# A change to a kernel

A Trainium2 kernel in raw Bass. Each change is traced through the code before it is run; then its result is given, and at the end why.

## The inputs

From the reference program:

~~~python
kernel_name = 'mk_prb_d1_jaxref_r4_607e33'
_drawn_inputs = setup_inputs
def setup_inputs(seed: int=0):
    np.random.seed(seed)
    _w = jnp.asarray
    def _L0_attn_setup():
        import jax, jax.numpy as jnp
        import numpy as np
        EMBED_DIM = 256
        NUM_HEADS = 16
        HEAD_DIM = EMBED_DIM // NUM_HEADS
        SCALING = HEAD_DIM ** (-0.5)
        key = jax.random.key(seed)
        k1, k2, k3, k4, k5 = jax.random.split(key, 5)
        B, S, E, H = (2, 512, EMBED_DIM, NUM_HEADS)
        x = jax.random.normal(k1, (B, S, E), dtype=jnp.float32)
        W_A = jax.random.normal(k2, (H, E), dtype=jnp.float32) * E ** (-0.5)
        W_V = jax.random.normal(k3, (E, E), dtype=jnp.float32) * E ** (-0.5)
        W_O = jax.random.normal(k4, (E, E), dtype=jnp.float32) * E ** (-0.5)
        b_O = jax.random.normal(k5, (E,), dtype=jnp.float32) * 0.01
        return {'x': x, 'W_A': W_A, 'W_V': W_V, 'W_O': W_O, 'b_O': b_O}
    _L0_attn_in = _L0_attn_setup()
    def _L0_ffn_setup():
        import jax, jax.numpy as jnp
        import numpy as np
        B, S, D, E, K = (4, 512, 256, 8, 2)
        H = 4 * D
        key = jax.random.key(seed)
        k0, k1, k2, k3 = jax.random.split(key, 4)
        x = jax.random.normal(k0, (B, S, D), dtype=jnp.float32)
        router_w = jax.random.normal(k1, (E, D), dtype=jnp.float32) * 0.02
        w1 = jax.random.normal(k2, (E, H, D), dtype=jnp.float32) * 0.02
        w2 = jax.random.normal(k3, (E, D, H), dtype=jnp.float32) * 0.02
        return {'x': x, 'router_w': router_w, 'w1': w1, 'w2': w2}
    _L0_ffn_in = _L0_ffn_setup()
    _d = {'L0_attn_x': _L0_attn_in['x'], 'L0_attn_W_A': _L0_attn_in['W_A'], 'L0_attn_W_V': _L0_attn_in['W_V'], 'L0_attn_W_O': _L0_attn_in['W_O'], 'L0_attn_b_O': _L0_attn_in['b_O'], 'L0_ffn_router_w': _L0_ffn_in['router_w'], 'L0_ffn_w1': _L0_ffn_in['w1'], 'L0_ffn_w2': _L0_ffn_in['w2']}
    _x0 = _d['L0_attn_x']
    _d['L0_attn_x'] = jax.random.normal(jax.random.fold_in(jax.random.key(seed), 1), (4, 1024, 256), dtype=_x0.dtype)
    del _x0
    return _d
def setup_inputs(seed=0):
    import zlib
    import numpy as np
    out = dict(_drawn_inputs(seed))
    spreads = {}
    factors = {'L0_attn_W_A': 2.862, 'L0_attn_b_O': 5.825}
    for name, (base, spread) in spreads.items():
        noise = np.random.default_rng([zlib.crc32(name.encode()), seed]).standard_normal(out[name].shape)
        drawn = base * np.exp(spread * noise) if base else spread * noise
        out[name] = jnp.asarray(drawn.astype(out[name].dtype))
    for name, factor in factors.items():
        out[name] = (out[name] * factor).astype(out[name].dtype)
    return out
~~~

## The kernel

This version passes the check below. Parts that the changes do not touch are left out, as marked.

~~~python
import itertools
from contextlib import ExitStack
import concourse.bass as bass
from concourse import mybir
F32 = mybir.dt.float32
F16 = mybir.dt.float16
BF16 = mybir.dt.bfloat16
I32 = mybir.dt.int32
U32 = mybir.dt.uint32
ALU = mybir.AluOpType
ACT = mybir.ActivationFunctionType
AX = mybir.AxisListType
P = 128
B, S, D = 4, 1024, 256
NH, HD = 16, 16
NE, H = 8, 1024
TOK = B * S
NT = TOK // P
NJ = S // P
KD = D // P
KH = H // P
NP = 32
TS = 256
NTILE = (2 * TOK) // TS + NE - 2
NCOL = NTILE * TS // P
ROW = D + NE
PADROWS = 2 * P
NZ = S + P
HG = NH // NJ
NU = B * NJ
SH = 5
LATE = NU - NJ
MAYBE = 2 * TOK // TS
MIX = MAYBE - 1
FAR = 99.0
PC = 2
PIECE = 1024
NPIECE = NE * 4
PRE = 4
KB = 16
NBLK = 2 * NT // KB
NPAIR = NT // 2
NWARM = 40
BIG = 1e30
SCALE = float(HD) ** -0.5
EPS = 1e-5
C_ID, C_S, C_PAD = 0, P, P + NTILE + 1
C_KEY, C_E = C_PAD + NCOL, C_PAD + NCOL + NE
C_F = C_E + NE
C_UT, C_ONE, C_NI = 0, P, 2 * P
C_B = 3 * P
C_TOK, C_IR = 0, 4 * NT
C_H = C_IR + P
def build(nc, x, wlz, wvT, woT, b_o, w1T, w2T, const_f, const_b, const_h, zeros, out):
    x_g = x.rearrange("(b t p) d -> t p b d", p=P, t=NJ)
    x_cp = x.rearrange("(b a r) d -> b a (r d)", a=P, b=B)
    out_b = out[0:TOK, :].rearrange("(b a r) d -> b a (r d)", a=P, b=B)
    out_pair = out[0:TOK, :].rearrange("(g t p) d -> g p t d", p=P, t=2)
    w1_v = w1T.rearrange("e (k p) h -> e k p h", p=P)
    w2_v = w2T.rearrange("e (f c p) d -> e f p c d", p=P, f=2)
    with ExitStack() as ctx:
        xn_dram = nc.dram_tensor("xn_table", [TOK + PADROWS, ROW], F32).ap()
        z_dram = nc.dram_tensor("z_reversed", [B, NJ, HG, 2, NZ], BF16).ap()
        xn_g = xn_dram[0:TOK, :].rearrange("(b t p) d -> t p b d", p=P, t=NJ)
        xn_w8 = xn_dram[0:TOK, :].rearrange("(b t p) d -> p t b d", p=P, t=NJ)
        cursor = [16512]
        def sb(name, shape, dt, zone=None):
            size = 4 if dt in (F32, I32, U32) else 2
            for n in shape[1:]:
                size *= n
            c = cursor if zone is None else zone
            t = nc.alloc_sbuf_tensor_at(name, shape, dt, offset=c[0])
            c[0] += (size + 31) // 32 * 32
            return t
        w1_at = cursor[0]
        w1s = sb("w1s", [P, NE, 2, KD, H], BF16)
        w2_at = cursor[0]
        w2s = sb("w2s", [P, NE, KH, 2 * D], BF16)
        EXP = 2 * KD * H * 2
        xnT = sb("xnT", [P, NPAIR, 2 * D], F32, [w1_at + 4 * EXP])
        vlast = sb("v_last", [P, 2, NH, NJ, HD], BF16, [w2_at + 7 * EXP])
        ch = sb("const_h", [P, C_H], F16, [w1_at + 2 * EXP])
        xw = sb("x_normed", [P, NT, D], F32, [w2_at + 3 * EXP])
        xs1 = sb("x_sorted1", [P, 2, ROW], F32, [w2_at + 6 * EXP])
        zone = [w2_at + 3 * EXP]
        ohr = sb("onehot_r", [P, 2, KB, P], F16, zone)
        oha = sb("onehot_a", [P, 2, KB, NCOL], F16, zone)
        ohv = sb("onehot_v", [P, 2, KB, NCOL], F16, zone)
        ge = sb("tile_ge", [P, 2, NTILE + 1, NE], F32, zone)
        idf = sb("list_f", [P, 2, NCOL], F32, zone)
        stage = [sb(f"w_stage{i}", [P, PIECE], F32, [at + half * EXP // 2])
                 for i, (at, half) in enumerate(itertools.product((w2_at + 2 * EXP, w1_at + 3 * EXP), range(2)))]
        stage.append(sb("w_stage4", [P, PIECE], F32))
        xs2 = sb("x_sorted2", [P, 2, 2, ROW], F32, [cursor[0]])
        tz = sb("toeplitz", [P, 2, HG, 2, S], BF16)
        zone = [cursor[0]]
        vs = sb("v_split", [P, 3, 2, NH, NJ, HD], BF16)
        av = sb("attn_conv", [P, 3, 2, NH * HD, NJ // 2], F32, zone)
        assert zone[0] == cursor[0]
        zone = [cursor[0]]
        at = sb("attn_rows", [P, 4, D], F32, zone)
        y = sb("y", [P, 2, D], F32, zone)
        bo = sb("b_o", [P, D], F32, zone)
        xs = sb("x_sorted", [P, 2, ROW], F32, zone)
        xh = sb("x_halves", [P, 2, 2, D], BF16, zone)
        wo = sb("w_o", [P, KD, D], F32, zone)
        xT = sb("xT_split", [P, 2, 2, KD, TS], BF16, zone)
        act = sb("gelu", [P, 2, 2 * TS], F32, zone)
        gh = sb("gelu_hi", [P, KH, TS], BF16, zone)
        gl_at = zone[0]
        gl = sb("gelu_lo", [P, KH, TS], BF16, zone)
        main_end = zone[0]
        zone = [cursor[0]]
        zhl = sb("z_split", [P, 2, NZ], BF16, zone)
        ez = sb("z_exp", [P, S], F32, zone)
        prob = sb("prob", [P, NT, NE], F32, zone)
        t8 = sb("route_t8", [P, NT, NE], F32, zone)
        prod = sb("rank_of", [P, NT, 2, NE], F32, [zone[0]])
        q8 = sb("route_q8", [P, NT, NE], F32, zone)
        cnt = sb("route_cnt", [P, NT, NE], F32, zone)
        oh = sb("onehot", [P, NT, 2, NE], F32, zone)
        rank = sb("rank", [P, NE, NT], F32, zone)
        posf = sb("pos_f", [P, NT, 2], F32, zone)
        posi = sb("pos_i", [P, NT, 2], I32, zone)
        c32 = sb("cols32", [P, 4, NT], F32, zone)
        first_e = sb("not_first_expert", [P, NT, NE], BF16, zone)
        first_t = sb("not_first_tile", [P, NE, NT], BF16, zone)
        both = sb("mask", [P, NE, NT], BF16, zone)
        prefix = sb("mask_prefix", [P, NE, NT], BF16, zone)
        colA = sb("place_col", [P, 2 * NT, 2], F16, zone)
        colR = sb("place_row", [P, 2 * NT, 2], F16, zone)
        colL = sb("column_label", [P, NTILE, 2], F16, zone)
        lab = sb("tile_label", [P, 2, NTILE + 1], F32, zone)
        last = sb("last_tile", [P, 2, NE], F32, zone)
        ends = sb("mixed_end", [P, 4], F32, zone)
        assert zone[0] <= gl_at, (zone[0], gl_at)
        zone = [gl_at]
        wcat = sb("w_cat", [P, KD, NP], F32, zone)
        wv = sb("w_v", [P, KD, D], F32, zone)
        cb = sb("const_b", [P, C_B], BF16, zone)
        st = sb("stats", [P, NJ, 6], F32, zone)
        e64 = sb("expert_pairs", [P, 3, NE, NE], F32, zone)
        cursor[0] = max(main_end, zone[0])
        aoT = sb("attn_outT", [P, 2, KD, P], F32)
        cf = sb("const_f", [P, C_F], F32)
        mv = sb("mean_var", [P, NT, 2], F32)
        std = sb("std", [P, NT], F32)
        rstd = sb("rstd", [P, NT], F32)
        nmr = sb("minus_mean_rstd", [P, NT], F32)
        zst = sb("z_stats", [P, 8], F32)
        eps = sb("eps", [P, 1], F32)
        warm = sb("warm", [P, 1], F32)
        e8 = sb("per_expert", [P, 8, NE], F32)
        e8i = sb("per_expert_i", [P, 3, NE], I32)
        teoh = sb("tile_onehot", [P, NTILE + 1, NE], BF16)
        tef = sb("tile_place_f", [P, NTILE + 2], F32)
        tei = sb("tile_place", [P, NTILE + 2], I32)
        idt = sb("list", [P, NCOL], U32)
        cv = sb("conv_lo", [P, NJ, HG * HD], F32)
        g8 = sb("gate8", [P, 2, NE], F32)
        gate = sb("gate", [P, 3, 2], F32)
        assert cursor[0] <= nc.sbuf_usable_end, (cursor[0], nc.sbuf_usable_end)
        bank = [ctx.enter_context(nc.psum_tensor(f"bank{i}", [P, 512], F32)) for i in range(4)]
        psz = ctx.enter_context(nc.psum_tensor("bank45", [P, 2, 512], F32))
        bank6 = ctx.enter_context(nc.psum_tensor("bank6", [P, 512], F32))
        bank7 = ctx.enter_context(nc.psum_tensor("bank7", [P, 512], F32))
        ps_t = (bank[0], bank[1], bank6, bank7)
        ps_lg = (bank[2], bank[0])
        ps_v = 3 * [bank[3], bank[1], bank6, bank7, bank[0]] + [bank[1]]
        ps_cnt = bank[2][:, 0:2 * NE]
        ps_list = bank[2][:, P:P + NCOL]
        ps_h = [bank[0], bank[1], bank[2], bank[0]]
        ps_c = bank[3][:, :].rearrange("p (l i c) -> p l i c", l=2, c=HG * HD)
        ps_x = bank6
        ps_ot, ps_o = ([b[:, h * D:(h + 1) * D] for b in (bank7, bank[3])] for h in range(2))
        ident = cf[:, C_ID:C_ID + P]
        def sems(text):
            return [ctx.enter_context(nc.semaphore(n)) for n in text.split()]
        cf_in, cb_in, ch_in, wcat_in, wv_in, wo_in, pads_out, x_out, xn_out, z_out, w8_out = sems(
            "cf_in cb_in ch_in wcat_in wv_in wo_in pads_out x_out xn_out z_out w8_out")
        x_in = sems(" ".join(f"x_in{g}" for g in range(NJ)))
        stage_in = sems(" ".join(f"stage_in{g}" for g in range(PRE + 1)))
        T_in = sems("T_in0 T_in1")
        g2_in = sems("g2_in0 g2_in1")
        x0_in, = sems("x0_in")
        ylo_done, = sems("ylo_done")
        psum_done, = sems("psum_done")
        xT_in = sems("xT_in0 xT_in1")
        acc_out, = sems("acc_out")
        consts_done, zpad_done, stats_done, aggr_done, std_done, rstd_done, coef_done, xn_done, xnp_done = sems(
            "consts_done zpad_done stats_done aggr_done std_done rstd_done coef_done xn_done xnp_done")
        tp_done, evac_done, lg_done, lgT_done, lgt_done, lgread_done, whi_done, wlo_done = sems(
            "tp_done evac_done lg_done lgT_done lgt_done lgread_done whi_done wlo_done")
        vmm_done, vhi_done, vneg_done, vlo_done = sems("vmm_done vhi_done vneg_done vlo_done")
        zmax_done, zneg_done, zexp_done, zrec_done, zhi_done, zsplit_done = sems(
            "zmax_done zneg_done zexp_done zrec_done zhi_done zsplit_done")
        route, rsub_done, route_exp, mask_done, gates_done, cnt_done, order_done = sems(
            "route rsub_done route_exp mask_done gates_done cnt_done order_done")
        starts_done, label, labels_done = sems("starts_done label labels_done")
        cols_done, ohv_done, rows_done, listmm_done, list_done, tiles_done = sems(
            "cols_done ohv_done rows_done listmm_done list_done tiles_done")
        g_in, g1_in, xtp_done, xhi_done, xlo_done, g1_done, gelu_done, glo_done, g2_done, y_done = sems(
            "g_in g1_in xtp_done xhi_done xlo_done g1_done gelu_done glo_done g2_done y_done")
        g8_done, gate_done, conv_done, convlo_done, aoevac_done, aotp_done, aoT_done, wo_done, at_done = sems(
            "g8_done gate_done conv_done convlo_done aoevac_done aotp_done aoT_done wo_done at_done")
        def by_act(t):
            return t % B < (2 if t // B in (0, NJ - 1) else 1)
        def normed_wait(eng, n):
            act_has = sum(by_act(t) for t in range(n))
            eng.wait_ge(xn_done, act_has)
            if n > act_has:
                eng.wait_ge(xnp_done, n - act_has)
        def w_piece(place, q):
            if q < 2:
                return w1s[:, place, 0, q], w1s[:, place, 1, q], lambda s: s[:, :]
            half = w2s[:, place, (q - 2) * KH // 2:(q - 1) * KH // 2]
            return half[:, :, 0:D], half[:, :, D:2 * D], lambda s: s[:, :].rearrange("p (c d) -> p c d", d=D)
        def v_place(b):
            return vlast if b == B - 1 else vs[:, b]
        def acc_before(n):
            return 2 * n + sum(u % 2 for m in range(n) for u in proj_at(m))
        def conv_at(n):
            if n < 5:
                return [PC + 2 * n - 2, PC + 2 * n - 1] if n > 0 else []
            return [n + SH] if n + SH < NU else []
        def proj_at(n):
            if n < 5:
                return [0, 1] if n == 4 else []
            late = LATE + 3
            if n < late:
                return [n - 3]
            u = LATE + 2 * (n - late)
            return [u, u + 1] if u < NU else []
        def rows_of(n):
            if n > MAYBE:
                return xs2[:, n % 2]
            return xs1 if n == 1 else xs
        def rows_wait(eng, n):
            if n > MAYBE:
                eng.wait_ge(g2_in[n % 2], 32 * ((n - MAYBE + 1) // 2))
            elif n == 1:
                eng.wait_ge(g1_in, 32)
            else:
                eng.wait_ge(g_in, 32 * max(n, 1))
        def added_in(u):
            return next(n for n in range(MAYBE) if u // 2 * 2 + 1 in proj_at(n))
        def out_place(u):
            return u % 2 if u >= LATE else 0
        def for_tiles(eng, run, landed=None):
            def units(n):
                run(n, [divmod(u, NJ) for u in conv_at(n)], [divmod(u, NJ) for u in proj_at(n)])
            for n in range(MAYBE):
                units(n)
            eng.wait_ge(tiles_done, 1)
            used = eng.value_load(tei[0:1, NTILE + 1:NTILE + 2], min_val=2 * TOK // TS, max_val=NTILE)
            with ExitStack() as nest:
# ... lines 257 to 265 left out
        def _(sp):
            def x_load(g):
                sp.dma_start(xw[:, B * g:B * (g + 1), :], x_g[g]).then_inc(x_in[g], 16)
# ... lines 269 to 276 left out
            sp.dma_start(cb[:, :], const_b).then_inc(cb_in, 16)
            sp.dma_start(ch[:, :], const_h).then_inc(ch_in, 16)
            for g in range(NJ):
                normed_wait(sp, B * (g + 1))
# ... lines 281 to 283 left out
            def load_piece(c):
                e = sp.value_load(e8i[0:1, 2, c // 4:c // 4 + 1], min_val=0, max_val=NE - 1)
                if c > PRE:
                    sp.wait_ge(wlo_done, c)
                _hi, _lo, view = w_piece(c // 4, c % 4)
                src = w1_v[e, c % 4] if c % 4 < 2 else w2_v[e, c % 4 - 2]
                sp.dma_start(view(stage[min(c, PRE)]), src).then_inc(stage_in[min(c, PRE)], 16)
            def toeplitz(u):
                src = z_dram[u // NJ, u % NJ]
                src = bass.AP(src.tensor, src.offset, [[1, P], [NZ, HG * 2], [1, S]])
                sp.dma_start(tz[:, u % 2].rearrange("p h l s -> p (h l) s"), src).then_inc(T_in[u % 2], 16)
            def x_turn(n):
                sp.wait_ge(xlo_done, n + 1)
                sp.wait_ge(g1_done, 4 * (n - 1))
                for m in range(2):
                    sp.dma_start(xT[:, n % 2, :, :, m * P:(m + 1) * P].rearrange("p l k n -> p (l k) n"),
                                 xh[:, m].rearrange("p l d -> p (l d)"), transpose=True).then_inc(xT_in[n % 2], 16)
                if n >= MAYBE:
                    sp.wait_ge(xT_in[n % 2], 32 * (n // 2))
# ... lines 303 to 312 left out
            load_piece(PRE)
            sp.wait_ge(list_done, 1)
            sp.dma_start(wo[:, :, :], woT.rearrange("(k p) n -> p k n", p=P)).then_inc(wo_in, 16)
            sp.dma_start(bo[:, :], b_o.partition_broadcast(P)).then_inc(wo_in, 16)
            def reload(u):
                if u + 2 < NU:
                    sp.wait_ge(conv_done, u + 1)
                    toeplitz(u + 2)
            for u in range(PC):
                reload(u)
            for n in range(MAYBE):
# ... lines 324 to 327 left out
                x_turn(n + 2)
            sp.wait_ge(tiles_done, 1)
            used = sp.value_load(tei[0:1, NTILE + 1:NTILE + 2], min_val=2 * TOK // TS, max_val=NTILE)
            with ExitStack() as nest:
# ... lines 332 to 335 left out
        def _(pool):
            nc.gpsimd.memset(zhl[:, :, S:NZ], 0.0).then_inc(zpad_done, 1)
            def norm(t):
                nc.gpsimd.tensor_scalar(xw[:, t, :], xw[:, t, :], rstd[:, t:t + 1], nmr[:, t:t + 1], ALU.mult,
                                        ALU.add).then_inc(xnp_done, 1)
            for g in range(NJ):
# ... lines 342 to 348 left out
            def gather(n):
                for m in range(2):
                    nc.gpsimd.indirect_dma_start(
                        out=rows_of(n)[:, m, :], out_offset=None, in_=xn_dram[:, :],
                        in_offset=bass.IndirectOffsetOnAxis(ap=idt[:, 2 * n + m:2 * n + m + 1], axis=0),
                    ).then_inc(g2_in[n % 2] if n > MAYBE else g1_in if n == 1 else g_in, 16)
# ... lines 355 to 385 left out
            def landed(n):
                pool.wait_ge(acc_out, 16 * acc_before(n + 1))
                if n + 3 < NTILE:
                    rows_wait(pool, n + 3)
            def add_rows(n, b, j):
                pool.wait_ge(at_done, NJ * b + j + 1)
                pool.wait_ge(acc_out, 16 * (acc_before(n) + 2))
                k = (j - 1) % 4
                nc.gpsimd.dma_start(out_pair[(NJ // 2) * b + j // 2], at[:, k:k + 2, :],
                                    accum_op=ALU.add).then_inc(acc_out, 16)
            done = [0]
            def step(ins):
                done[0] += 1
                ins.then_inc(label, 1)
                pool.wait_ge(label, done[0])
            def labels():
                pool.wait_ge(starts_done, 1)
                step(nc.gpsimd.tensor_tensor(ends[:, 2:3], ends[:, 0:1], ends[:, 1:2], ALU.add))
                step(nc.gpsimd.tensor_scalar(ends[:, 2:3], ends[:, 2:3], 0.5, FAR, ALU.is_lt, ALU.mult))
                step(nc.gpsimd.tensor_tensor(ends[:, 3:4], ends[:, 0:1], ends[:, 2:3], ALU.add))
                step(nc.gpsimd.tensor_tensor(ends[:, 2:3], ends[:, 2:3], ends[:, 1:2], ALU.subtract))
# ... lines 407 to 412 left out
                for m in range(2):
                    step(nc.gpsimd.tensor_scalar(colL[:, :, m], lab[:, 0, 0:NTILE], 2.0, float(m - 2), ALU.mult, ALU.add))
                nc.gpsimd.tensor_scalar(colL[:, MIX, 1:2], ends[:, 3:4], 2.0, -2.0, ALU.mult, ALU.add
                                        ).then_inc(labels_done, 1)
            pool.wait_ge(mask_done, 1)
            pool.wait_ge(route_exp, 1)
            step(nc.gpsimd.tensor_tensor(t8[:, :, :], both[:, :, :].rearrange("p e t -> p t e"), prob[:, :, :],
                                         ALU.mult))
            pool.wait_ge(psum_done, 1)
            nc.gpsimd.tensor_tensor(t8[:, :, :], t8[:, :, :], c32[:, 3, :].unsqueeze(2).to_broadcast([P, NT, NE]),
                                    ALU.mult).then_inc(gates_done, 1)
            labels()
            pool.wait_ge(gates_done, 1)
# ... lines 426 to 430 left out
            pool.wait_ge(z_out, 16 * B)
            pool.wait_ge(list_done, 1)
            gather(0)
            gather(1)
# ... lines 435 to 438 left out
            def std_of(g):
                a.wait_ge(aggr_done, B * (g + 1))
                nc.scalar.activation(std[:, B * g:B * (g + 1)], mv[:, B * g:B * (g + 1), 1], ACT.Sqrt,
                                     bias=eps[:, :]).then_inc(std_done, 1)
            def norm(t):
                if t % B == 0:
                    a.wait_ge(coef_done, t // B + 1)
                nc.scalar.activation(xw[:, t, :], xw[:, t, :], ACT.Identity, bias=nmr[:, t:t + 1],
                                     scale=rstd[:, t:t + 1]).then_inc(xn_done, 1)
            def turned_in(i):
                a.wait_ge(tp_done, i + 1)
                nc.scalar.activation(xnT[:, i, :], ps_t[i % 4][:, :], ACT.Copy).then_inc(evac_done, 1)
            def logits_out(h):
                a.wait_ge(lg_done, NJ // 2 * (h + 1))
                nc.scalar.activation(ez[:, h * S // 2:(h + 1) * S // 2], psz[:, h, :], ACT.Copy).then_inc(lgT_done, 1)
            def v_hi(i):
                a.wait_ge(vmm_done, i + 1)
                b, j = i // 4, 2 * (i % 4)
                nc.scalar.activation(v_place(b)[:, 0, :, j:j + 2, :].rearrange("p h j d -> p j h d"),
                                     ps_v[i].rearrange("p (j h d) -> p j h d", j=2, h=NH),
                                     ACT.Copy).then_inc(vhi_done, 1)
            def v_lo(i):
                a.wait_ge(vneg_done, i + 1)
                b, j = i // 4, 2 * (i % 4)
                nc.scalar.activation(v_place(b)[:, 1, :, j:j + 2, :].rearrange("p h j d -> p j h d"),
                                     ps_v[i].rearrange("p (j h d) -> p j h d", j=2, h=NH),
                                     ACT.Copy).then_inc(vlo_done, 1)
            def split_hi(n, place, q):
                hi, _lo, view = w_piece(place, q)
                if n < 0:
                    a.wait_ge(stage_in[n + PRE], 16)
                    s = stage[n + PRE]
                else:
                    a.wait_ge(stage_in[PRE], 16 * (n + 1))
                    s = stage[PRE]
                nc.scalar.activation(hi, view(s), ACT.Copy).then_inc(whi_done, 1)
            def evacuate(u):
                a.wait_ge(conv_done, u + 1)
                nc.scalar.activation(cv[:, :, :], ps_c[:, 1], ACT.Copy).then_inc(convlo_done, 1)
            def x_hi(n):
                if n < 2:
                    a.wait_ge(xtp_done, n + 1)
                    nc.scalar.activation(xT[:, n, 0].rearrange("p k n -> p (k n)"), ps_x[:, :],
                                         ACT.Copy).then_inc(xhi_done, 1)
                else:
                    rows_wait(a, n)
                    if n > 2:
                        a.wait_ge(xT_in[(n - 1) % 2], 32 * ((n - 1) // 2))
                    nc.scalar.activation(xh[:, :, 0, :], rows_of(n)[:, :, 0:D], ACT.Copy).then_inc(xhi_done, 1)
# ... lines 488 to 528 left out
            def turned(b, j):
                a.wait_ge(aotp_done, NJ * b + j + 1)
                o = out_place(NJ * b + j)
                nc.scalar.activation(aoT[:, o, :, ::-1], ps_ot[o].rearrange("p (k n) -> p k n", k=KD),
                                     ACT.Copy).then_inc(aoT_done, 1)
# ... lines 534 to 560 left out
        def _(pe):
            def turn(i):
                normed_wait(pe, 2 * i + 2)
                if i >= 4:
                    pe.wait_ge(evac_done, i - 3)
                for t in range(2):
                    for k in range(KD):
                        ins = nc.tensor.transpose(ps_t[i % 4][:, (2 * t + k) * P:(2 * t + k + 1) * P],
                                                  xw[:, 2 * i + t, k * P:(k + 1) * P], ident)
                ins.then_inc(tp_done, 1)
            def logits(g):
                pe.wait_ge(evac_done, 2 * g + 2)
                for k in range(KD):
                    for b in range(B):
                        ins = nc.tensor.matmul(psz[NP * b:NP * (b + 1), g // 4, g % 4 * P:(g % 4 + 1) * P],
                                               wcat[:, k, :],
                                               xnT[:, 2 * g + b // 2, (2 * (b % 2) + k) * P:(2 * (b % 2) + k + 1) * P],
                                               start=(k == 0), stop=(k == KD - 1), skip_group_check=True)
                ins.then_inc(lg_done, 1)
            def logits_turn(h):
                pe.wait_ge(lgT_done, h + 1)
                for j in range(NJ // 2):
                    ins = nc.tensor.transpose(ps_lg[h][:, j * P:(j + 1) * P],
                                              ez[:, (h * NJ // 2 + j) * P:(h * NJ // 2 + j + 1) * P], ident)
                ins.then_inc(lgt_done, 1)
            def values(i, halves=(0, 1)):
                b, j = i // 4, 2 * (i % 4)
# ... lines 588 to 591 left out
                for h in halves:
                    t = B * (j + h) + b
                    for k in range(KD):
                        ins = nc.tensor.matmul(ps_v[i][:, h * D:(h + 1) * D],
                                               xnT[:, t // 2, (2 * (t % 2) + k) * P:(2 * (t % 2) + k + 1) * P],
                                               wv[:, k, :], start=(h + k == 0), stop=False,
                                               skip_group_check=True)
                if 1 in halves:
                    ins.then_inc(vmm_done, 1)
            def minus_hi(i):
                b, j = i // 4, 2 * (i % 4)
                pe.wait_ge(vhi_done, i + 1)
                nc.tensor.matmul(ps_v[i].rearrange("p (j h d) -> p j h d", j=2, h=NH), cb[:, C_NI:C_NI + P],
                                 v_place(b)[:, 0, :, j:j + 2, :].rearrange("p h j d -> p j h d"),
                                 start=False, stop=True, skip_group_check=True).then_inc(vneg_done, 1)
            def counts():
                pe.wait_ge(mask_done, 1)
                nc.tensor.matmul(ps_cnt[:, 0:NE], cb[:, C_ONE:C_ONE + P], prefix[:, :, NT - 1],
                                 start=True, stop=True, skip_group_check=True)
                nc.tensor.matmul(ps_cnt[:, NE:2 * NE], cb[:, C_UT:C_UT + P], prefix[:, :, NT - 1],
                                 start=True, stop=True, skip_group_check=True).then_inc(cnt_done, 1)
            def list_block(u):
                pe.wait_ge(rows_done, u + 1)
                pe.wait_ge(ohv_done, u + 1)
                for k in range(KB):
                    ins = nc.tensor.matmul(ps_list, ohr[:, u % 2, k], ohv[:, u % 2, k],
                                           start=(u == 0 and k == 0), stop=(u == NBLK - 1 and k == KB - 1),
                                           skip_group_check=True)
                ins.then_inc(listmm_done, 1)
            def x_turn(n):
                rows_wait(pe, n)
                if n > 0:
                    pe.wait_ge(xlo_done, n)
                for k in range(KD):
                    for m in range(2):
                        ins = nc.tensor.transpose(ps_x[:, k * TS + m * P:k * TS + (m + 1) * P],
                                                  rows_of(n)[:, m, k * P:(k + 1) * P], ident)
                ins.then_inc(xtp_done, 1)
            def convolve(u, b, j):
                pe.wait_ge(T_in[j % 2], 16 * (NJ // 2 * b + j // 2) + 16)
# ... lines 632 to 634 left out
                for h in range(HG):
                    for k in range(NJ):
                        t = slice((NJ - 1 - k) * P, (NJ - k) * P)
                        c = slice(h * HD, (h + 1) * HD)
                        nc.tensor.matmul(ps_c[:, :, k:NJ, c], tz[:, j % 2, h, 0, t],
                                         v[:, :, HG * j + h, 0:NJ - k, :].rearrange("p l j d -> p l (j d)"),
                                         start=(k == 0), stop=False, skip_group_check=True)
                        ins = nc.tensor.matmul(ps_c[:, 0, k:NJ, c], tz[:, j % 2, h, 1, t],
                                               v[:, 0, HG * j + h, 0:NJ - k, :],
                                               start=False, stop=(k == NJ - 1), skip_group_check=True)
                ins.then_inc(conv_done, 1)
            def busy(count):
                pe.wait_ge(consts_done, 5)
                for _ in range(count):
                    nc.tensor.matmul(psz[:, 0, 0:D], first_t[:, :, :].rearrange("p e t -> p (e t)")[:, 0:P],
                                     first_e[:, :, :].rearrange("p t e -> p (t e)"), start=True, stop=True,
                                     skip_group_check=True)
# ... lines 652 to 683 left out
            def turn_out(b, j):
                if j == 0:
                    pe.wait_ge(aoevac_done, NJ * b + NJ)
                u = NJ * b + j
                if u > 0:
                    pe.wait_ge(at_done, u if u <= LATE else u - 1)
                for c in range(KD):
                    ins = nc.tensor.transpose(ps_ot[out_place(u)][:, c * P:(c + 1) * P],
                                              av[:, b % (B - 1), j // 4, c * P:(c + 1) * P, j % 4], ident)
                ins.then_inc(aotp_done, 1)
            def project_out(b, j):
                pe.wait_ge(aoT_done, NJ * b + j + 1)
                o = out_place(NJ * b + j)
                for c in range(KD):
                    ins = nc.tensor.matmul(ps_o[o], aoT[:, o, c, :], wo[:, c, :], start=(c == 0), stop=(c == KD - 1))
                ins.then_inc(wo_done, 1)
            def tile(n, convs, projs):
                e = pe.value_load(tei[0:1, n:n + 1], min_val=0, max_val=NE - 1)
# ... lines 702 to 709 left out
                for q in range(4):
# ... lines 711 to 714 left out
                    for c in (2 * q, 2 * q + 1):
                        o = ps_h[q][:, (c % 2) * TS:(c % 2 + 1) * TS]
                        for m in range(2 if n == MIX else 1):
                            rows = slice(m * P, (m + 1) * P) if n == MIX else slice(0, TS)
                            for k in range(KD):
                                for wl, xl in ((0, 0), (0, 1), (1, 0)):
                                    ins = nc.tensor.matmul(o[:, rows], w1s[:, half[m], wl, k, c * P:(c + 1) * P],
                                                           xT[:, n % 2, xl, k, rows],
                                                           start=(k == 0 and wl + xl == 0),
                                                           stop=(k == KD - 1 and wl == 1))
                    ins.then_inc(g1_done, 1)
                    if q == 1 and len(convs) == 2:
                        convolve(NJ * convs[0][0] + convs[0][1], *convs[0])
# ... lines 728 to 741 left out
                for m in range(2):
                    if n > 0:
                        pe.wait_ge(y_done, 2 * n + m - 1)
                    for c in range(KH):
# ... lines 746 to 748 left out
                        nc.tensor.matmul(psz[:, m, :], hi, w2s[:, half[m], c, :], start=(c == 0), stop=False,
                                         skip_group_check=True)
                        ins = nc.tensor.matmul(psz[:, m, 0:D], lo, w2s[:, half[m], c, 0:D], start=False,
                                               stop=(c == KH - 1), skip_group_check=True)
                    ins.then_inc(g2_done, 1)
                    if m == 0:
                        for p in projs[1:] if convs else projs:
# ... lines 756 to 758 left out
            pe.wait_ge(vlo_done, NPAIR)
            pe.wait_ge(tiles_done, 1)
            for_tiles(pe, tile)
        @block.vector
        def _(v):
# ... lines 764 to 768 left out
            def stats(t):
                if t == 0:
                    v.wait_ge(x0_in, 16)
                elif t % B == 0 or t == 2:
                    v.wait_ge(x_in[t // B], 16)
                nc.vector.bn_stats(st[:, t % NJ, :], xw[:, t, :]).then_inc(stats_done, 1)
            def aggr(t):
                v.wait_ge(stats_done, t + 1)
                nc.vector.bn_aggr(mv[:, t, :], st[:, t % NJ, :]).then_inc(aggr_done, 1)
            def coefs(g):
                lo, hi = B * g, B * (g + 1)
                v.wait_ge(std_done, g + 1)
                nc.vector.reciprocal(rstd[:, lo:hi], std[:, lo:hi]).then_inc(rstd_done, 1)
                v.wait_ge(rstd_done, g + 1)
                nc.vector.scalar_tensor_tensor(nmr[:, lo:hi], mv[:, lo:hi, 0], -1.0, rstd[:, lo:hi],
                                               ALU.mult, ALU.mult).then_inc(coef_done, 1)
            for t in range(NT):
                stats(t)
# ... lines 787 to 792 left out
            done = [0]
            def step(ins):
                done[0] += 1
                ins.then_inc(route, 1)
                v.wait_ge(route, done[0])
            def wide(col):
                return col.unsqueeze(2).to_broadcast([P, NT, NE])
            v.wait_ge(consts_done, 5)
            c = [c32[:, i, :] for i in range(4)]
            def flat(z):
                return z.rearrange("p a b -> p (a b)")
            def z_max(part, lo, hi):
                v.wait_ge(lg_done, hi)
                nc.vector.tensor_reduce(zst[:, 4 + part:5 + part],
                                        psz[:, :, :].rearrange("p a n -> p (a n)")[:, lo * P:hi * P], AX.X,
                                        ALU.max).then_inc(zmax_done, 1)
            def top_two(h):
                ts = slice(h * NT // 2, (h + 1) * NT // 2)
                def wide_half(col):
                    return col[:, ts].unsqueeze(2).to_broadcast([P, NT // 2, NE])
                v.wait_ge(lgt_done, h + 1)
                lg = ps_lg[h][:, :].rearrange("p (t n) -> p t n", n=NP)[:, :, NH:NH + NE]
                left = lg
                for i in range(2):
                    step(nc.vector.tensor_reduce(c[i][:, ts], left, AX.X, ALU.max))
                    step(nc.vector.tensor_tensor(q8[:, ts, :], left, wide_half(c[i]), ALU.is_equal))
                    if i == 0:
                        nc.vector.tensor_tensor(prob[:, ts, :], lg, wide_half(c[0]), ALU.subtract).then_inc(rsub_done, 1)
                    step(nc.vector.tensor_tensor_scan(flat(cnt[:, ts, :]), flat(first_e[:, ts, :]), flat(q8[:, ts, :]),
                                                      0.0, ALU.mult, ALU.add))
                    step(nc.vector.scalar_tensor_tensor(oh[:, ts, i, :], cnt[:, ts, :], 1.0, q8[:, ts, :],
                                                        ALU.is_equal, ALU.mult))
                    if i == 0:
                        nc.vector.scalar_tensor_tensor(t8[:, ts, :], oh[:, ts, 0, :], -BIG, lg, ALU.mult, ALU.add
                                                       ).then_inc(lgread_done, 1)
                        v.wait_ge(lgread_done, h + 1)
                        left = t8[:, ts, :]
            z_max(0, 0, NJ // 2)
            top_two(0)
            top_two(1)
            step(nc.vector.tensor_tensor(both[:, :, :], oh[:, :, 0, :].rearrange("p t e -> p e t"),
                                         oh[:, :, 1, :].rearrange("p t e -> p e t"), ALU.add))
            nc.vector.tensor_tensor_scan(flat(prefix[:, :, :]), flat(first_t[:, :, :]), flat(both[:, :, :]), 0.0, ALU.mult,
                                         ALU.add).then_inc(mask_done, 1)
            z_max(1, NJ // 2, NJ)
            v.wait_ge(zmax_done, 2)
            nc.vector.tensor_reduce(zst[:, 0:1], zst[:, 4:6], AX.X, ALU.max).then_inc(zmax_done, 1)
            v.wait_ge(zmax_done, 3)
            nc.vector.tensor_scalar(zst[:, 1:2], zst[:, 0:1], -SCALE, None, ALU.mult).then_inc(zneg_done, 1)
            v.wait_ge(route_exp, 1)
            step(nc.vector.tensor_reduce(c[2], prob[:, :, :], AX.X, ALU.add))
            nc.vector.reciprocal(c[3], c[2]).then_inc(psum_done, 1)
            v.wait_ge(cnt_done, 1)
            e = [e8[:, i, :] for i in range(8)]
            key, before, held_by = (e64[:, i, :, :] for i in range(3))
            step(nc.vector.tensor_scalar(e8i[:, 0, :], ps_cnt[:, 0:NE], float(TS - 1), None, ALU.add))
            step(nc.vector.tensor_scalar(e8i[:, 1, :], e8i[:, 0, :], 8, None, ALU.arith_shift_right))
            step(nc.vector.tensor_copy(e[0], e8i[:, 1, :]))
            step(nc.vector.scalar_tensor_tensor(e[1], ps_cnt[:, 0:NE], float(NE), cf[:, C_KEY:C_KEY + NE],
                                                ALU.mult, ALU.add))
            step(nc.vector.tensor_tensor(before, e[1].unsqueeze(1).to_broadcast([P, NE, NE]),
                                         e[1].unsqueeze(2).to_broadcast([P, NE, NE]), ALU.is_gt))
            step(nc.vector.tensor_tensor(held_by, before, e[0].unsqueeze(1).to_broadcast([P, NE, NE]), ALU.mult))
            step(nc.vector.tensor_reduce(e[2], held_by, AX.X, ALU.add))
            step(nc.vector.tensor_tensor(e[6], e[2], e[0], ALU.add))
            step(nc.vector.scalar_tensor_tensor(e[7], e[0], float(TS), ps_cnt[:, 0:NE], ALU.mult, ALU.subtract))
            step(nc.vector.scalar_tensor_tensor(last[:, 0], e[7], float(P), e[6], ALU.is_ge, ALU.mult))
            step(nc.vector.tensor_scalar(last[:, 1], e[7], float(P), -FAR, ALU.is_lt, ALU.mult))
            step(nc.vector.tensor_tensor(last[:, 1], last[:, 1], e[6], ALU.subtract))
            nc.vector.tensor_reduce(ends[:, 0:2], last[:, :, :], AX.X, ALU.max).then_inc(starts_done, 1)
            step(nc.vector.scalar_tensor_tensor(e[3], e[2], float(TS), ps_cnt[:, NE:2 * NE], ALU.mult, ALU.add))
            step(nc.vector.tensor_tensor(rank[:, :, :], prefix[:, :, :],
                                         e[3].unsqueeze(2).to_broadcast([P, NE, NT]), ALU.add))
            step(nc.vector.tensor_tensor(
                prod[:, :, :, :], oh[:, :, :, :],
                rank[:, :, :].rearrange("p e t -> p t e").unsqueeze(2).to_broadcast([P, NT, 2, NE]), ALU.mult))
            step(nc.vector.tensor_reduce(posf[:, :, :], prod[:, :, :, :], AX.X, ALU.add))
            pf, pi = flat(posf[:, :, :]), flat(posi[:, :, :])
            step(nc.vector.tensor_scalar(pi, pf, -1.0, None, ALU.add))
            step(nc.vector.tensor_scalar(pi, pi, 7, None, ALU.arith_shift_right))
            twice = [P, 2 * NT, 2]
            step(nc.vector.tensor_copy(colA[:, :, :], pi.unsqueeze(2).to_broadcast(twice)))
            step(nc.vector.scalar_tensor_tensor(colR[:, :, :], colA[:, :, :], -float(P),
                                                pf.unsqueeze(2).to_broadcast(twice), ALU.mult, ALU.add))
            step(nc.vector.tensor_reduce(e[4], before, AX.X, ALU.add))
            step(nc.vector.tensor_tensor(key, e[4].unsqueeze(1).to_broadcast([P, NE, NE]),
                                         cf[:, C_E:C_E + NE].unsqueeze(2).to_broadcast([P, NE, NE]), ALU.is_equal))
            step(nc.vector.tensor_tensor(key, key, cf[:, C_E:C_E + NE].unsqueeze(1).to_broadcast([P, NE, NE]),
                                         ALU.mult))
            step(nc.vector.tensor_reduce(e[5], key, AX.X, ALU.add))
            nc.vector.tensor_copy(e8i[:, 2, :], e[5]).then_inc(order_done, 1)
            v.wait_ge(zexp_done, 1)
            nc.vector.reciprocal(zst[:, 3:4], zst[:, 2:3]).then_inc(zrec_done, 1)
            v.wait_ge(ch_in, 16)
            v.wait_ge(xn_out, 16 * NJ)
            tok = ch[:, C_TOK:C_TOK + 4 * NT].rearrange("p (k h) -> p k h", h=2)
            def pairs(rows):
                return rows.rearrange("p k (c h) -> p k c h", h=2)
            def labelled(row, n):
                return pairs(row.unsqueeze(1).to_broadcast([P, KB, n]))
            def per_row(col, n):
                return col.unsqueeze(2).to_broadcast([P, KB, n // 2, 2])
            def one_hots(u):
                if u >= 2:
                    v.wait_ge(listmm_done, u - 1)
                k = slice(KB * u, KB * (u + 1))
                nc.vector.tensor_tensor(pairs(ohr[:, u % 2]), labelled(ch[:, C_IR:C_IR + P], P), per_row(colR[:, k], P),
                                        ALU.is_equal).then_inc(rows_done, 1)
                if u == 0:
                    v.wait_ge(labels_done, 1)
                nc.vector.tensor_tensor(pairs(oha[:, u % 2]), labelled(flat(colL[:, :, :]), NCOL), per_row(colA[:, k], NCOL),
                                        ALU.is_equal).then_inc(cols_done, 1)
                v.wait_ge(cols_done, u + 1)
                nc.vector.tensor_tensor(pairs(ohv[:, u % 2]), pairs(oha[:, u % 2]), per_row(tok[:, k], NCOL),
                                        ALU.mult).then_inc(ohv_done, 1)
            for u in range(NBLK):
                one_hots(u)
                if u == 1:
                    v.wait_ge(zhi_done, 1)
                    nc.vector.scalar_tensor_tensor(zhl[:, 1, 0:S], ez[:, :], zst[:, 3:4], zhl[:, 0, 0:S],
                                                   ALU.mult, ALU.subtract).then_inc(zsplit_done, 1)
            v.wait_ge(listmm_done, NBLK)
            pad = cf[:, C_PAD:C_PAD + NCOL]
            step(nc.vector.scalar_tensor_tensor(idf[:, 0, :], ps_list, 0.0, pad, ALU.is_equal, ALU.mult))
            step(nc.vector.scalar_tensor_tensor(idf[:, 1, :], ps_list, 0.0, idf[:, 0, :], ALU.is_le, ALU.add))
            nc.vector.scalar_tensor_tensor(idt[:, :], ps_list, float(TOK // 2 - 1), idf[:, 1, :],
                                           ALU.add, ALU.add).then_inc(list_done, 1)
            wide_tiles = [P, NTILE + 1, NE]
            tiles = lab[:, 0, :].unsqueeze(2).to_broadcast(wide_tiles)
            step(nc.vector.tensor_tensor(ge[:, 0], tiles, e[6].unsqueeze(1).to_broadcast(wide_tiles), ALU.is_gt))
            step(nc.vector.tensor_tensor(ge[:, 1], tiles, e[2].unsqueeze(1).to_broadcast(wide_tiles), ALU.is_gt))
            step(nc.vector.tensor_tensor(teoh[:, :, :], ge[:, 1], ge[:, 0], ALU.subtract))
            step(nc.vector.tensor_reduce(tef[:, 0:NTILE + 1], ge[:, 0], AX.X, ALU.add))
            step(nc.vector.tensor_scalar(tef[:, 0:NTILE + 1], tef[:, 0:NTILE + 1], float(NE - 1), None, ALU.min))
            step(nc.vector.tensor_reduce(c[0][:, 0:1], e[0], AX.X, ALU.add))
            step(nc.vector.tensor_scalar(c[0][:, 1:2], ends[:, 3:4], FAR, -2.0, ALU.is_lt, ALU.mult))
            step(nc.vector.scalar_tensor_tensor(tef[:, NTILE + 1:NTILE + 2], c[0][:, 1:2], 1.0, c[0][:, 0:1],
                                                ALU.add, ALU.add))
            nc.vector.tensor_copy(tei[:, :], tef[:, :]).then_inc(tiles_done, 1)
            def split_lo(n, place, q):
                hi, lo, view = w_piece(place, q)
                v.wait_ge(whi_done, n + PRE + 1)
                s = stage[n + PRE] if n < 0 else stage[PRE]
                nc.vector.tensor_tensor(lo, view(s), hi, ALU.subtract).then_inc(wlo_done, 1)
            def x_lo(n):
                v.wait_ge(xhi_done, n + 1)
                if n < 2:
                    nc.vector.tensor_tensor(xT[:, n, 1].rearrange("p k n -> p (k n)"), ps_x[:, :],
                                            xT[:, n, 0].rearrange("p k n -> p (k n)"),
                                            ALU.subtract).then_inc(xlo_done, 1)
                else:
                    nc.vector.tensor_tensor(xh[:, :, 1, :], rows_of(n)[:, :, 0:D], xh[:, :, 0, :],
                                            ALU.subtract).then_inc(xlo_done, 1)
            def gates(n):
                rows_wait(v, n)
                if n > 0:
                    v.wait_ge(gate_done, n)
                held = teoh[:, MIX:NTILE + 1:NTILE - MIX] if n == MIX else teoh[:, n:n + 1].to_broadcast([P, 2, NE])
                nc.vector.tensor_tensor(g8[:, :, :], rows_of(n)[:, :, D:ROW], held,
                                        ALU.mult).then_inc(g8_done, 1)
                v.wait_ge(g8_done, n + 1)
                nc.vector.tensor_reduce(gate[:, n % 3, :], g8[:, :, :], AX.X, ALU.add).then_inc(gate_done, 1)
            def rows(b, j):
                u = NJ * b + j
                v.wait_ge(wo_done, u + 1)
                if u >= 4:
                    v.wait_ge(acc_out, 16 * acc_before(added_in(u - 4) + 1))
                nc.vector.tensor_tensor(at[:, j % 4, :], ps_o[out_place(NJ * b + j)], bo[:, :],
                                        ALU.add).then_inc(at_done, 1)
            def conv_sum(u, b, j):
                v.wait_ge(convlo_done, u + 1)
                dst = av[:, b % (B - 1), :, HG * HD * j:HG * HD * (j + 1), :].rearrange("p f c i -> p f i c")
                nc.vector.tensor_tensor(dst, ps_c[:, 0].rearrange("p (f i) c -> p f i c", f=2),
                                        cv[:, :, :].rearrange("p (f i) c -> p f i c", f=2),
                                        ALU.add).then_inc(aoevac_done, 1)
            def tile(n, convs, projs):
# ... lines 969 to 990 left out
                for m in range(2):
# ... lines 992 to 994 left out
                    nc.vector.tensor_scalar(y[:, m, :], psz[:, m, D:2 * D], gate[:, n % 3, m:m + 1], None,
                                            ALU.mult).then_inc(ylo_done, 1)
                    v.wait_ge(ylo_done, 2 * n + m + 1)
                    nc.vector.scalar_tensor_tensor(y[:, m, :], psz[:, m, 0:D], gate[:, n % 3, m:m + 1], y[:, m, :],
                                                   ALU.mult, ALU.add).then_inc(y_done, 1)
                    if m == 0:
                        for p in projs[1:] if convs else projs:
# ... lines 1002 to 1010 left out
def kernel(**inputs):
# ... lines 1012 to 1019 left out
    cf[:, [C_S + MIX, C_S + NTILE]] = -FAR
    cf[:, C_PAD:C_PAD + NCOL] = TOK // 2 + (np.arange(NCOL) % 2)[None, :] * P + np.arange(P)[:, None]
    cf[:, C_KEY:C_KEY + NE] = NE - 1 - np.arange(NE)
    cf[:, C_E:C_E + NE] = np.arange(NE)
# ... lines 1024 to 1027 left out
    cb = cb.astype(ml_dtypes.bfloat16)
    tok = np.arange(NT) % B * S + np.arange(NT) // B * P
    tok = tok[None, :] + np.arange(P)[:, None] - TOK // 2
    ch = np.zeros((P, C_H), np.float16)
    ch[:, C_TOK:C_TOK + 4 * NT] = np.repeat(tok + (tok >= 0), 4, axis=1)
    ch[:, C_IR:C_IR + P] = np.arange(P) + 1
    def laid(a, *order):
        a = np.asarray(a)
        return np.ascontiguousarray(a.transpose(order) if order else a)
# ... lines 1037 to 1039 left out
    arrays = {
# ... lines 1041 to 1048 left out
        "const_b": cb,
        "const_h": ch,
        "zeros": np.zeros((PADROWS, ROW), np.float32),
    }
    nc = bacc.Bacc("TRN2", target_bir_lowering=False, num_devices=1)
    args = [nc.dram_tensor(n, a.shape, mb.dt.from_np(a.dtype), kind="ExternalInput").ap() for n, a in arrays.items()]
    args.append(nc.dram_tensor("out", (TOK + PADROWS, D), F32, kind="ExternalOutput").ap())
# ... lines 1056 to 1059 left out
~~~

## The check

Each version is built for the chip and then run in the instruction-level simulator with its race detector on. The run must end, and the outputs must be finite and agree with the reference within bounds. A version can fail by a data race, a semaphore race, a deadlock, NaN or inf, wrong values, a read of memory that it has not written, or a refusal by the build. The simulator fills memory that was never written with NaN and refuses most reads of bytes that still belong to an earlier tile. The race detector takes semaphore waits and drains, with what follows from them, as order. Queue order serves between TensorE's matmuls and transposes, except in the row-tile case below; on another engine it does not order a compute instruction's write after an earlier compute instruction's read, whatever the distance. It also counts as data races, when nothing orders them, two engines on one PSUM bank and 32-partition quadrant, reads included; two matmuls from different row tiles of one tiling mode into one bank and quadrant; and two Pool instructions in which different Q7 cores both read or both write the same 16 partitions, the cores being counted from each operand's start partition. A wait on an engine's compute instruction covers its earlier compute instructions. Most reads of SBUF or PSUM bytes last written under another tensor's name are refused, padding included.

## Change 1, to the kernel above

~~~diff
--- before.py
+++ after.py
@@ -84,7 +84,7 @@
         xs1 = sb("x_sorted1", [P, 2, ROW], F32, [w2_at + 6 * EXP])
         zone = [w2_at + 3 * EXP]
         ohr = sb("onehot_r", [P, 2, KB, P], F16, zone)
-        oha = sb("onehot_a", [P, 2, KB, NCOL], F16, zone)
+        tok32 = sb("tok_f", [P, 2 * NT], F32, zone)
         ohv = sb("onehot_v", [P, 2, KB, NCOL], F16, zone)
         ge = sb("tile_ge", [P, 2, NTILE + 1, NE], F32, zone)
         idf = sb("list_f", [P, 2, NCOL], F32, zone)
@@ -127,7 +127,7 @@
         first_t = sb("not_first_tile", [P, NE, NT], BF16, zone)
         both = sb("mask", [P, NE, NT], BF16, zone)
         prefix = sb("mask_prefix", [P, NE, NT], BF16, zone)
-        colA = sb("place_col", [P, 2 * NT, 2], F16, zone)
+        colA = sb("place_col", [P, 2 * NT], F32, zone)
         colR = sb("place_row", [P, 2 * NT, 2], F16, zone)
         colL = sb("column_label", [P, NTILE, 2], F16, zone)
         lab = sb("tile_label", [P, 2, NTILE + 1], F32, zone)
@@ -197,8 +197,8 @@
         route, rsub_done, route_exp, mask_done, gates_done, cnt_done, order_done = sems(
             "route rsub_done route_exp mask_done gates_done cnt_done order_done")
         starts_done, label, labels_done = sems("starts_done label labels_done")
-        cols_done, ohv_done, rows_done, listmm_done, list_done, tiles_done = sems(
-            "cols_done ohv_done rows_done listmm_done list_done tiles_done")
+        tok_done, ohv_done, rows_done, listmm_done, list_done, tiles_done = sems(
+            "tok_done ohv_done rows_done listmm_done list_done tiles_done")
         g_in, g1_in, xtp_done, xhi_done, xlo_done, g1_done, gelu_done, glo_done, g2_done, y_done = sems(
             "g_in g1_in xtp_done xhi_done xlo_done g1_done gelu_done glo_done g2_done y_done")
         g8_done, gate_done, conv_done, convlo_done, aoevac_done, aotp_done, aoT_done, wo_done, at_done = sems(
@@ -828,6 +828,8 @@
                         v.wait_ge(lgread_done, h + 1)
                         left = t8[:, ts, :]
             z_max(0, 0, NJ // 2)
+            v.wait_ge(ch_in, 16)
+            nc.vector.tensor_copy(tok32[:, :], ch[:, C_TOK:C_TOK + 4 * NT:2]).then_inc(tok_done, 1)
             top_two(0)
             top_two(1)
             step(nc.vector.tensor_tensor(both[:, :, :], oh[:, :, 0, :].rearrange("p t e -> p e t"),
@@ -871,8 +873,8 @@
             step(nc.vector.tensor_scalar(pi, pf, -1.0, None, ALU.add))
             step(nc.vector.tensor_scalar(pi, pi, 7, None, ALU.arith_shift_right))
             twice = [P, 2 * NT, 2]
-            step(nc.vector.tensor_copy(colA[:, :, :], pi.unsqueeze(2).to_broadcast(twice)))
-            step(nc.vector.scalar_tensor_tensor(colR[:, :, :], colA[:, :, :], -float(P),
+            step(nc.vector.tensor_copy(colA[:, :], pi))
+            step(nc.vector.scalar_tensor_tensor(colR[:, :, :], colA[:, :].unsqueeze(2).to_broadcast(twice), -float(P),
                                                 pf.unsqueeze(2).to_broadcast(twice), ALU.mult, ALU.add))
             step(nc.vector.tensor_reduce(e[4], before, AX.X, ALU.add))
             step(nc.vector.tensor_tensor(key, e[4].unsqueeze(1).to_broadcast([P, NE, NE]),
@@ -883,9 +885,8 @@
             nc.vector.tensor_copy(e8i[:, 2, :], e[5]).then_inc(order_done, 1)
             v.wait_ge(zexp_done, 1)
             nc.vector.reciprocal(zst[:, 3:4], zst[:, 2:3]).then_inc(zrec_done, 1)
-            v.wait_ge(ch_in, 16)
+            v.wait_ge(tok_done, 1)
             v.wait_ge(xn_out, 16 * NJ)
-            tok = ch[:, C_TOK:C_TOK + 4 * NT].rearrange("p (k h) -> p k h", h=2)
             def pairs(rows):
                 return rows.rearrange("p k (c h) -> p k c h", h=2)
             def labelled(row, n):
@@ -900,11 +901,11 @@
                                         ALU.is_equal).then_inc(rows_done, 1)
                 if u == 0:
                     v.wait_ge(labels_done, 1)
-                nc.vector.tensor_tensor(pairs(oha[:, u % 2]), labelled(flat(colL[:, :, :]), NCOL), per_row(colA[:, k], NCOL),
-                                        ALU.is_equal).then_inc(cols_done, 1)
-                v.wait_ge(cols_done, u + 1)
-                nc.vector.tensor_tensor(pairs(ohv[:, u % 2]), pairs(oha[:, u % 2]), per_row(tok[:, k], NCOL),
-                                        ALU.mult).then_inc(ohv_done, 1)
+                for i in range(KB):
+                    q = KB * u + i
+                    ins = nc.vector.tensor_scalar(ohv[:, u % 2, i], flat(colL[:, :, :]), colA[:, q:q + 1], tok32[:, q:q + 1],
+                                                  ALU.is_equal, ALU.mult)
+                ins.then_inc(ohv_done, 1)
             for u in range(NBLK):
                 one_hots(u)
                 if u == 1:
~~~

### Trace

1. The diff, hunk by hunk.
 - Hunk 1: the SBUF buffer `oha` goes. `tok32` `[P, 64]` F32 takes its place after `ohr`, in the zone at `w2_at + 3 * EXP`. `ohv`, `ge` and `idf` shift down.
 - Hunk 2: `colA` becomes `[P, 64]` F32.
 - Hunk 3: semaphore `cols_done` becomes `tok_done`.
 - Hunk 4: Vector gets `wait_ge(ch_in, 16)` and a `tensor_copy` into `tok32`, between `z_max(0, 0, NJ // 2)` and `top_two(0)`.
 - Hunk 5: `colA` is written unpaired, and `colR` reads it broadcast.
 - Hunk 6: the wait on `ch_in` becomes a wait on `tok_done`, ahead of `wait_ge(xn_out, 16 * NJ)`.
 - Hunk 7: the two wide `tensor_tensor` instructions and the `cols_done` wait become 16 `tensor_scalar` instructions per block, and the last one increments `ohv_done`.

2. Addresses of the zone. `EXP = 2 * 2 * 1024 * 2 = 8192`. Offsets below count from `w2_at + 3 * EXP`.
 - `xw` is `[P, 32, 256]` F32, 32768 bytes, at 0..32767; each `t` takes 1024 bytes.
 - `ohr` is 2*16*128*2 = 8192 bytes, at 0..8191.
 - `tok32` is 64*4 = 256 bytes, at 8192..8447.
 - `NTILE = 32 + 6 = 38` and `NCOL = 76`, so `ohv` is 2*16*76*2 = 4864 bytes, at 8448..13311.
 - `ge` is 2*39*8*4 = 2496 bytes, at 13312..15807. `idf` is 608 bytes, at 15808..16415.

 `tok32` therefore lies on `xw[:, 8, 0:64]`. The zone shrinks, so space raises no issue.

3. New operands.
 - The copy reads `ch[:, 0:128:2]`, 64 F16 elements, and writes 64 F32 elements. Both are in SBUF and the shapes match. `ch` sits at `w1_at + 2 * EXP`, and its DMA is covered by `ch_in` 16.
 - The `tensor_scalar` takes `flat(colL)` `[P, 76]`, two `[P, 1]` scalars that are both F32, and the output `ohv[:, u % 2, i]` `[P, 76]`. The Trainium skill (DVE: scalar operands) asks that two pointer scalars share a dtype, and these do.
 - All operands start at partition 0. Token values up to 2048 in magnitude are exact in F16, as is the product of 0 or 1 with them. The arithmetic gives the values of the old pair of instructions.

4. `colA` and `colR`. `colA` keeps its size: 64*2*2 = 256 bytes before, 64*4 = 256 after. `step(nc.vector.tensor_copy(colA[:, :], pi))` waits on `route` before `colR` reads it. The broadcast `[P, 64, 2]` equals `twice`. The later `step` waits and the FIFO place of `one_hots` leave `colA` landed before its use as a scalar. This closes.

5. The block loop, by hand.
 - u=0: q runs 0..15. Before the first `tensor_scalar` stands `wait_ge(labels_done, 1)`, so `colL` is ready. The 16 writes go to disjoint rows of `ohv[:, 0]`, and `ohv_done` becomes 1 on the last; a wait on it covers the earlier ones. PE waits `ohv_done >= 1`.
 - u=2: `wait_ge(listmm_done, 1)` means block 0's matmuls are finished before `ohv[:, 0]` is rewritten.
 - u=3: q runs 48..63, the last columns of `tok32`; `listmm_done >= 2` frees slot 1.

 With `oha` gone, `cols_done` has no printed user left, and no instruction lacks an intermediate value. This closes.

6. `ge` and `idf` now share `w2s` place 4 (8192..16383), with a small end in place 5. Could a weight piece land there early? Place 4 needs pieces c = 18 and 19, whose `load_piece` waits `wlo_done >= c`. Every `split_lo` is defined after the instruction that increments `tiles_done` in Vector's stream, so those pieces come later than the last reads of `ge` and `idf`. `xs1` starts at 24576, beyond them.

7. `tok_done`: one increment, one wait for 1, both on Vector. It gives the scalar read of `tok32` its order. Nothing printed writes 8192..8447 between the copy and the blocks: normalised `xw` rows are older, `ohr` ends at 8191, and `ohv` starts at 8448.

8. Who still uses the bytes of `xw[:, 8, 0:64]` when the copy runs? Three kinds of access touch them: the load and normalising write, the PE transpose in `turn(4)`, and the store of the normed rows to `xn_dram`. What orders the copy after each?
 - Among the waits before the copy are `consts_done` 5, `lg_done` 4 inside `z_max(0, 0, 4)`, and `ch_in` 16.
 - `lg_done` 4 comes from `logits(3)`, which waits `evac_done >= 8`. ACT counts that after `tp_done >= 8`, so `turn(0)` to `turn(7)` are finished; they read t = 0..15, t = 8 included. `turn(4)` itself waits through `normed_wait(pe, 10)`. The transposes and the normalising writes are thus ordered before the copy.

9. The store remains. SP runs `for g in range(NJ): normed_wait(sp, B * (g + 1))`; the DMA lines (281 to 283) are left out. The target view `xn_g`, the counter `xn_out` and the wait of `16 * NJ` = 128 fit eight stores of four `t` each. Group 2 is t = 8..11, and it reads `xw[:, 8]`. Its completion is counted on `xn_out`.
 - Is there a wait on `xn_out` ahead of the copy in Vector's stream? The printed one is `v.wait_ge(xn_out, 16 * NJ)`, after the `zrec_done` instruction, far below the copy. It formerly stood before the first write into this zone, `ohr` in `one_hots(0)`. `tok32` now writes the zone before it.
 - Is there an indirect order? The chain to `lg_done` runs SP load, norm, PE, ACT, PE, with no link that waits for the store. `ch_in` belongs to a load issued before the stores, and the Trainium skill (DMA) says that DMAs on one queue are not ordered in completion; only the full semaphore shows that one has finished. `consts_done` counts constants and is awaited before any of this.
 - Lines 787 to 792 of Vector's stream are left out. They stand around `aggr` and `coefs`; a wait there for all the stores would make the later printed wait needless, and nothing printed points to one.

10. The consequence. The DMA of group 2 reads `xw[:, 8, 0:64]` while Vector may write `tok32` on the same bytes, and nothing orders the two. If the write lands first, the table rows of t = 8 carry token numbers, or the read meets bytes last written under another name. That depends on timing; the missing order does not.

11. Weighing. Operands, values, space and the `ohv` handshake all close. One fault remains: the early `tensor_copy` into `tok32`, over live `xw` rows, ahead of `wait_ge(xn_out, 16 * NJ)`. A write against an unordered DMA read is a data race on every schedule as the detector judges it. A refused read or wrong rows would need the copy to win. The forecast is a data race, with the left-out store lines as the only reserve.

Verdict before the run: it fails with a data race (chance of passing: 5 in 100).

### Result

The version read memory that it had not written, or went out of bounds.

~~~text
RuntimeError: Attempt to read data for sbuf tensor x_normed_54 (id: 11) accessed memory that's potentially conflicting with
  - tok_f_57 (line 72, 
~~~

## Trying a fix

Step 9 found it, and step 10 named the refused read: `x_normed_54` is `xw`, and `tok_f_57` is `tok32`, allocated at line 72 of the message, which is cut there. The conversion must follow `v.wait_ge(xn_out, 16 * NJ)`; moving it there needs no extra space.

~~~diff
--- before.py
+++ after.py
@@ -829,6 +829,4 @@
                         left = t8[:, ts, :]
             z_max(0, 0, NJ // 2)
-            v.wait_ge(ch_in, 16)
-            nc.vector.tensor_copy(tok32[:, :], ch[:, C_TOK:C_TOK + 4 * NT:2]).then_inc(tok_done, 1)
             top_two(0)
             top_two(1)
@@ -886,6 +884,8 @@
             v.wait_ge(zexp_done, 1)
             nc.vector.reciprocal(zst[:, 3:4], zst[:, 2:3]).then_inc(zrec_done, 1)
+            v.wait_ge(ch_in, 16)
+            v.wait_ge(xn_out, 16 * NJ)
+            nc.vector.tensor_copy(tok32[:, :], ch[:, C_TOK:C_TOK + 4 * NT:2]).then_inc(tok_done, 1)
             v.wait_ge(tok_done, 1)
-            v.wait_ge(xn_out, 16 * NJ)
             def pairs(rows):
                 return rows.rearrange("p k (c h) -> p k c h", h=2)
~~~

The full count of `xn_out` puts all eight stores before `tok32` is written, and `tok_done` still orders the copy before its use as a scalar. `ch` stays live until the blocks, as it did before the change. Addresses and counts do not move. The remaining risk is a fault of the new `tensor_scalar` form or of the shifted `ge` and `idf` that the early failure hid; the trace finds none, so a pass is likely. Chance of passing: 91 in 100.

The patched version passed the check.

The run confirms that the copy may stand after `v.wait_ge(xn_out, 16 * NJ)`; the patched version was not run on a chip. The patch cures the fault and gives up the early conversion. A buffer off the `xw` bytes could keep it, if 256 bytes per partition are free there. "all eight stores" rests on left-out lines 281 to 283, and so does taking the refused reader to be a store, since the printed part of the message does not name the reading instruction.

## Why change 1 failed

The checker refuses most reads of bytes last written under another tensor's name; the need for order before reuse comes from the code. Before the change, Vector's first write into this zone was `ohr` in `one_hots(0)`, behind the wait on `xn_out`.

A chip can be harmed: the Trainium skill's DMA page makes the full completion semaphore the only sign that a DMA is finished, so the store could put token numbers into the table. Not run.

The trace in hindsight. The deciding steps 2, 8 and 9 hold on recount. The patched version passed once the copy followed the wait that step 9 names.

Step 11 chose the wrong kind of failure. It said "A refused read or wrong rows would need the copy to win" and ranked the race first, because the missing order holds on every schedule. It did not weigh which of the store and the copy was likely to run first, nor the chance that a refused read stops the run before a race is reported.

The printed material gave both halves: `tok32` and `xw` are separate names over one address, and the check refuses most reads of bytes last written under another name. Step 10 had already written that outcome down and called it a matter of timing.

Step 6 holds: `split_lo` is a local function, so it can be called only after its `def` has run, and each of its instructions follows the `tiles_done` instruction in Vector's stream. Step 8 leaves one access out of its three kinds, the read of `xw[:, 8, :]` by `bn_stats`; it comes before the normalising write, so the conclusion stands.

To carry over. When a new buffer takes over bytes in a shared zone and its write is moved earlier, find the wait that released the zone's previous owner, outgoing DMAs included, and check that it, or another order after the same accesses, stands before the new first write. If the two buffers have different names, weigh a refused read alongside a race.
